# A change to a kernel

A Trainium2 kernel in Tile for eight cores. Each change is traced through the code before it is run; then its result is given, and at the end why.

## The inputs

From the reference program:

~~~python
kernel_name = 'mk_sandwich_d1_jaxref_r8_49f40a'
~~~

The reference program's inputs, by name, type and shape, before any split over the cores:

~~~text
L0_attn_x: bfloat16 [8, 512, 128]
L0_attn_w_qkv: bfloat16 [128, 6144]
L0_attn_w_out: bfloat16 [1024, 128]
L0_ffn_router_W: bfloat16 [128, 15]
L0_ffn_router_b: bfloat16 [15]
L0_ffn_sW1: bfloat16 [128, 128]
L0_ffn_sb1: bfloat16 [128]
L0_ffn_sW2: bfloat16 [128, 128]
L0_ffn_sb2: bfloat16 [128]
L0_ffn_eW1: bfloat16 [15, 128, 128]
L0_ffn_eb1: bfloat16 [15, 128]
L0_ffn_eW2: bfloat16 [15, 128, 128]
L0_ffn_eb2: bfloat16 [15, 128]
~~~

## The kernel

This version passes the check below.

~~~python
from contextlib import ExitStack
import concourse.bass as bass
import concourse.tile as tile
from concourse import mybir
from concourse.masks import make_identity
from concourse.kernels.custom_comms.mesh import tile_mesh_allgather_device
F32 = mybir.dt.float32
BF = mybir.dt.bfloat16
AF = mybir.ActivationFunctionType
ALU = mybir.AluOpType
AX = mybir.AxisListType
GROUPS = [list(range(8))]
ALL8 = ("core_a", "core_b", "hbm")
P = 128
NB = 4
H = 8
E = 15
SCALE = 128 ** -0.5
EPS = 1e-5
BIG = 1e30
SHIFT = 0.25
def input_shard_spec():
    return {
        "L0_attn_x": (ALL8, None, None),
        "L0_attn_w_out": (ALL8, None),
    }
def kernel(tc, ins, outs):
    with ExitStack() as es:
        _body(tc, ins, outs, es)
class Plan:
    LAT = {("pe", "act"): 0.2, ("pe", "dve"): 0.2, ("act", "pe"): 0.05, ("act", "dve"): 0.15, ("dve", "act"): 0.21,
           ("dve", "pe"): 0.2, ("dve", "dve"): 0.15, ("act", "act"): 0.14, ("pe", "pe"): 0.0}
    SLOTS = {"s": 4, "e": 2, "c": 2}
    def __init__(self):
        self.ops = {}
    def op(self, name, eng, dur, deps, fn, acq=None, rel=(), late=0.0, tail=0.0, ready=0.0):
        engs, durs = (eng, dur) if isinstance(eng, tuple) else ((eng,), (dur,))
        if not isinstance(late, dict):
            late = {d: late for d in deps}
        self.ops[name] = dict(name=name, engs=engs, durs=durs, deps=deps, fn=fn, acq=acq, rel=rel, late=late, tail=tail, ready=ready)
    def priorities(self):
        users = {n: [] for n in self.ops}
        for o in self.ops.values():
            for d in o["deps"]:
                users[d].append(o)
        pr = {}
        def of(n):
            if n not in pr:
                o = self.ops[n]
                pr[n] = min(o["durs"]) + max(
                    [o["tail"]] + [0.15 + u["late"].get(n, 0.0) + of(u["name"]) for u in users[n]])
            return pr[n]
        for n in self.ops:
            of(n)
        return pr
    def order(self):
        pr = self.priorities()
        users = {}
        for o in self.ops.values():
            for t in o["rel"]:
                users.setdefault(t, []).append(o["name"])
        free = {"pe": 0.0, "act": 0.0, "dve": 0.0}
        slots = {k: [0.0] * n for k, n in self.SLOTS.items()}
        end, on, left, out = {}, {}, dict(self.ops), []
        while left:
            best = None
            for eng in free:
                cands = []
                for o in left.values():
                    if eng not in o["engs"] or any(d not in end for d in o["deps"]):
                        continue
                    t = max([free[eng]] + [end[d] + self.LAT[on[d], eng] + o["late"].get(d, 0.0) for d in o["deps"]])
                    if o["acq"]:
                        if not slots[o["acq"]]:
                            continue
                        t = max(t, min(slots[o["acq"]]) + 0.05)
                    dur = o["durs"][o["engs"].index(eng)]
                    if len(o["engs"]) > 1:
                        other = 1 - o["engs"].index(eng)
                        t2 = max([free[o["engs"][other]]] + [end[d] + self.LAT[on[d], o["engs"][other]] for d in o["deps"]])
                        if t2 + o["durs"][other] < t + dur:
                            continue
                    cands.append((t, -pr[o["name"]], dur, o))
                if not cands:
                    continue
                first = min(c[:3] for c in cands)
                pick = min((c for c in cands if c[0] < first[0] + min(0.3, 0.6 * first[2]) + 1e-9), key=lambda c: c[1])
                if best is None or pick[0] < best[0][0]:
                    best = pick, eng
            (t, _, dur, o), eng = best
            free[eng] = t + dur
            end[o["name"]], on[o["name"]] = t + dur, eng
            if o["acq"]:
                slots[o["acq"]].remove(min(slots[o["acq"]]))
            for n in o["rel"]:
                users[n].remove(o["name"])
                if not users[n]:
                    slots[self.ops[n]["acq"]].append(t + dur)
            del left[o["name"]]
            out.append((o, eng, t))
        return out
    def issue(self):
        for word in ORDER.split():
            name, eng = (word + ":").split(":")[:2]
            self.ops[name]["fn"](eng)
ORDER = """
g0 f1 G0:dve g1 a1 G1:act z0 g7 t0 g5 G7:dve z1 G5:act wm l0 t1 g6 j0 wa g4 G6:act z5 l1 z7 t5 G4:dve j1 g3 z6
G3:act l5 g2 z4 j5 t7 G2:dve u00 z3 t4 U00:dve u10 t3 z2 l4 U10:act u01 l7 l3 j4 q13 t2 U01:dve u11 v10 t6 l2
U11:dve b1 V10:act u31 j3 l6 i1 b0 U31:dve u30 i0 j2 v00 U30:dve b3 V00:act k1 u21 b2 i3 Q13:dve j7 u20 v11 i2
U21:dve v01 k3 U20:act b7 V11:dve q02 k2 V01:act b5 Q02:dve q01 j6 i7 b4 Q01:dve i5 v21 k0 b6 i4 V21:dve q03 k5 s11
i6 Q03:dve k4 q00 q10 tl Q00:dve k6 q11 s12 Q10:dve k7 s00 X12 Q11:dve s10 X11 s01 X10 p11 X01 p10 N11 X00 s13 s20
N10 X13 p01 s23 X20 N01 s21 p02 X23 s27 N02 X21 s22 p12 X22 s26 N12 p00 X27 v31 X26 N00 q12 s36 V31:act p22 Q12:act
c0sum N22 X36 s24 c0st s25 X24 s34 X25 v20 c0u s30 c0ln s31 V20:act c0x1 s33 X31 p21 c0st2 X30 p20 X34 N21 v30 c0ln2
s32 N20 V30:act s35 s37 X32 c0xt c2sum X35 c0T X37 p30 c2st c0xc c0xs c2ln c2u c0lg N30 X33 h02 p32 R02:act c0mx
c2x1 p31 c0ex c2st2 N32 h04 c2ln2 h05 c0cw h00 R04:act h06 R00:act c2xt h01 N31 c0Tc R06:act c2T h03 c0cc c2xs h07
c2xc ok R03:act c2lg c3sum R07:act c2mx R05:dve h21 c2ex h20 c3st h23 R21:act c2cw c3ln h22 c3u R20:act c2Tc c3x1
c2cc R22:act c3st2 R01:act R23:dve c3ln2 c3xt w w w w w w w c3T fl c3xc c3xs fd c3lg h30 c3mx h31 S00 c3ex h33 h32
S01 R31:act y00 R32:act c3cw y01 R30:act m1 S02 c3Tc W1:act m0 S03 m2 y02 S20 y10 c3cc W2:act S21 y03 S23 y11 f0st
y12 R33:act y13 f0u f0ln f1st w m3 y20 S22 f1ln W3:dve y21 y22 y23 f1u W0:act f0x f2st w y30 f2u f2ln y31 f1x y32
f2x y33 f3st f3u f3ln f3x
"""
def _body(tc, ins, outs, es):
    nc = tc.nc
    out = outs[0]
    x_in = ins["L0_attn_x"]
    wqkv = ins["L0_attn_w_qkv"]
    cst = es.enter_context(tc.tile_pool(name="cst", bufs=1))
    wk = es.enter_context(tc.tile_pool(name="wk", bufs=4))
    st = es.enter_context(tc.tile_pool(name="st", bufs=4))
    ps_s = es.enter_context(tc.tile_pool(name="ps_s", bufs=4, space=bass.MemoryType.PSUM))
    ps_e = es.enter_context(tc.tile_pool(name="ps_e", bufs=2, space=bass.MemoryType.PSUM))
    ps_c = es.enter_context(tc.tile_pool(name="ps_c", bufs=2, space=bass.MemoryType.PSUM))
    def mm_tile(shape, dt=F32, name="c"):
        return ps_c.tile(shape, dt, name=name, tag="c")
    def e_tile(shape, dt=F32, name="e"):
        return ps_e.tile(shape, dt, name=name, tag="e")
    def s_tile(shape, dt=F32, name="s"):
        return ps_s.tile(shape, dt, name=name, tag="s")
    x_sb = cst.tile([P, NB, 128], BF, name="x_sb")
    xv = x_in[0].rearrange("(b p) d -> p b d", p=P)
    nc.sync.dma_start(x_sb[:, 0:2, :], xv[:, 0:2, :])
    nc.scalar.dma_start(x_sb[:, 2:4, :], xv[:, 2:4, :])
    pid = nc.scalar.partition_id()
    wqu = cst.tile([P, 2, 2, 512], BF, name="wqu")
    for g in range(2):
        nc.sync.dma_start(wqu[:, g, :, :], wqkv[:, 0:2 * 1024].rearrange("k (t e) -> k t e", t=2)[:, :, g * 512:(g + 1) * 512])
    wown = cst.tile([P, 3, 128], BF, name="wown")
    nc.scalar.dma_start(
        wown[:],
        wqkv[:, 3072:6144].rearrange("k (t e) -> k t e", t=3)[:, :, bass.ds(pid * 128, 128)],
    )
    wvu = cst.tile([P, H * 128], BF, name="wvu")
    nc.sync.dma_start(wvu[:], wqkv[:, 2 * 1024:3 * 1024])
    wo = cst.tile([P, 128], BF, name="wo")
    nc.sync.dma_start(wo[:], ins["L0_attn_w_out"][:, :])
    w1o = cst.tile([P, 3, 128], BF, name="w1o")
    b1o = cst.tile([1, 3, 128], BF, name="b1o")
    sp = nc.sync.partition_id()
    for k, e in enumerate((sp, sp + 7)):
        nc.sync.dma_start(w1o[:, k, :], ins["L0_ffn_eW1"][bass.ds(e, 1), :, :].rearrange("e d h -> d (e h)"))
        nc.sync.dma_start(b1o[:, k, :], ins["L0_ffn_eb1"][bass.ds(e, 1), :])
    nc.sync.dma_start(w1o[:, 2, :], ins["L0_ffn_sW1"][:, :])
    nc.sync.dma_start(b1o[:, 2, :], ins["L0_ffn_sb1"][None, :])
    b2r = cst.tile([E + 1, 128], BF, name="b2r")
    rw = cst.tile([P, E], BF, name="rw")
    rb = cst.tile([1, E], BF, name="rb")
    w2 = cst.tile([P, E + 1, 128], BF, name="w2")
    zero = cst.tile([P, 512], BF, name="zero")
    nc.vector.memset(zero[:], 0.0)
    warm = e_tile([P, 512], F32, "warm")
    for k in range(8):
        nc.tensor.matmul(warm[:], zero[:, 0:128], zero[:], start=True, stop=True)
    ident = cst.tile([P, P], BF, name="ident")
    make_identity(nc, ident[:])
    nident = cst.tile([P, P], BF, name="nident")
    nc.gpsimd.tensor_scalar(nident[:], ident[:], -1.0, None, ALU.mult)
    ones = cst.tile([1, P], BF, name="ones")
    nc.vector.memset(ones[:], 1.0)
    nmean = cst.tile([P, P], BF, name="nmean")
    nc.gpsimd.memset(nmean[:], -1.0 / 128)
    brow = cst.tile([1, P], BF, name="brow")
    nc.gpsimd.memset(brow[:], 1.0 / (128 * SHIFT))
    epst = cst.tile([P, 1], F32, name="epst")
    nc.vector.memset(epst[:], EPS)
    vo = cst.tile([P, NB, H, 130], BF, name="vo")
    nc.gpsimd.memset(vo[:, :, :, 128:130], 1.0)
    tl0 = nc.scalar.preload_act_table_set("natural_log_exp_and_others")
    def ln_scale(src, nb):
        stats = st.tile([P, nb, 6], F32, name="stats")
        mv = st.tile([P, nb, 2], F32, name="mv")
        for b in range(nb):
            nc.vector.bn_stats(stats[:, b, :], src(b))
        for b in range(nb):
            nc.vector.bn_aggr(mv[:, b, :], stats[:, b, :])
        lnv = st.tile([P, nb], F32, name="lnv")
        rstd = st.tile([P, nb], F32, name="rstd")
        nc.scalar.activation(lnv[:], mv[:, :, 1], AF.Ln, bias=epst[:])
        last = nc.scalar.activation(rstd[:], lnv[:], AF.Exp, scale=-0.5)
        return mv, rstd, last
    def ln_apply(dst, src, mv, rstd, nb):
        for b in range(nb):
            nc.vector.tensor_scalar(dst(b), src(b), mv[:, b, 0:1], rstd[:, b:b + 1], ALU.subtract, ALU.mult)
    xn = cst.tile([P, NB, 128], BF, name="xn")
    mv, rstd, last = ln_scale(lambda b: x_sb[:, b, :], NB)
    ln_apply(lambda b: xn[:, b, :], lambda b: x_sb[:, b, :], mv, rstd, NB)
    wuT = cst.tile([P, 2, 2, 512], BF, name="wuT")
    au = cst.tile([P, H * 128], BF, name="au")
    def transpose_wu(g):
        wuT_ps = s_tile([P, 2, 512], BF, "wuT_ps")
        for t in range(2):
            for k in range(4):
                i = nc.tensor.transpose(wuT_ps[:, t, k * 128:(k + 1) * 128], wqu[:, g, t, k * 128:(k + 1) * 128], ident[:])
        return wuT_ps, i
    def au_mm(g):
        f = s_tile([P, 512], F32, "f")
        for k in range(4):
            hs = slice(k * 128, (k + 1) * 128)
            nc.tensor.matmul(f[:, hs], wuT[:, g, 0, hs], wuT[:, g, 1, hs], start=True, stop=True)
        return f
    def au_copy(g, f):
        return nc.scalar.activation(au[:, g * 512:(g + 1) * 512], f[:], AF.Copy, scale=SCALE)
    wu0, last = transpose_wu(0)
    with tc.issue_after(last.ins):
        xnT_ps = mm_tile([P, 512], BF, "xnT_ps")
        for b in range(NB):
            nc.tensor.transpose(xnT_ps[:, b * 128:(b + 1) * 128], xn[:, b, :], ident[:])
        xnT = cst.tile([P, 512], BF, name="xnT")
        nc.vector.tensor_copy(xnT[:], xnT_ps[:])
    nc.scalar.copy(wuT[:, 0, :, :], wu0[:])
    last = au_copy(0, au_mm(0))
    with tc.issue_after(last.ins):
        tl1 = nc.scalar.preload_act_table_set("silu_and_others")
    es.enter_context(tc.issue_after(tl1.ins))
    nc.vector.tensor_copy(wuT[:, 1, :, :], transpose_wu(1)[0][:])
    wT_ps = mm_tile([P, 3, 128], BF, "wT_ps")
    for k in range(3):
        nc.tensor.transpose(wT_ps[:, k, :], wown[:, k, :], ident[:])
    wT = cst.tile([P, 3, 128], BF, name="wT")
    nc.vector.tensor_copy(wT[:], wT_ps[:])
    f_ps = mm_tile([P, 2, 128], F32, "f_ps")
    nc.tensor.matmul(f_ps[:, 0, :], wT[:, 0, :], wT[:, 1, :], start=True, stop=True)
    nc.tensor.matmul(f_ps[:, 1, :], wT[:, 2, :], wo[:], start=True, stop=True)
    mine = cst.tile([P, 2 * 128], BF, name="mine")
    nc.vector.tensor_scalar(mine[:, :128], f_ps[:, 0, :], SCALE, None, ALU.mult)
    nc.vector.tensor_copy(mine[:, 128:], f_ps[:, 1, :])
    every = cst.tile([P, H, 2 * 128], BF, name="every")
    tile_mesh_allgather_device(tc, every[:], mine[:], "R p f -> S p R f", replica_groups=GROUPS)
    def behind(t):
        nc.gpsimd.tensor_copy(t, every[0:1, 0, 0:1])
    behind(w2[0:1, 0, 0:1])
    nc.sync.dma_start(rw[:], ins["L0_ffn_router_W"][:, :])
    nc.sync.dma_start(rb[:], ins["L0_ffn_router_b"][None, :])
    nc.sync.dma_start(b2r[:E, :], ins["L0_ffn_eb2"][:, :])
    nc.sync.dma_start(b2r[E:E + 1, :], ins["L0_ffn_sb2"][None, :])
    nc.sync.dma_start(w2[:, :E, :], ins["L0_ffn_eW2"][:, :, :].rearrange("e d h -> d e h"))
    nc.sync.dma_start(w2[:, E, :], ins["L0_ffn_sW2"][:, :])
    vu = cst.tile([P, NB, H * 128], BF, name="vu")
    quT = cst.tile([P, H, 512], BF, name="quT")
    qT = cst.tile([P, H, 512], BF, name="qT")
    silT = cst.tile([P, H, 512], BF, name="silT")
    def copy_on(eng, dst, src):
        (nc.scalar.copy if eng == "act" else nc.vector.tensor_copy)(dst, src)
    def qu_mm(h):
        m = e_tile([P, 512])
        nc.tensor.matmul(m[:], au[:, h * 128:(h + 1) * 128], xnT[:], start=True, stop=True)
        return m
    def qu_copy(eng, h, m):
        copy_on(eng, quT[:, h, :], m[:])
    def q_mm(hp, f, tile):
        m = tile([P, 2, 256])
        fs = slice(f * 256, f * 256 + 256)
        for k in range(2):
            nc.tensor.matmul(m[:, k, :], every[:, 2 * hp + k, 0:128], xnT[:, fs], start=True, stop=True)
        return m
    def q_copy(eng, hp, f, m):
        copy_on(eng, qT[:, 2 * hp:2 * hp + 2, f * 256:f * 256 + 256], m[:])
    def vu_mm(hp, c):
        m = e_tile([P, 2, 256])
        for b in range(2):
            nc.tensor.matmul(m[:, b, :], xnT[:, (2 * c + b) * 128:(2 * c + b + 1) * 128], wvu[:, hp * 256:hp * 256 + 256], start=True, stop=True)
        return m
    def vu_copy(eng, hp, c, m):
        copy_on(eng, vu[:, 2 * c:2 * c + 2, hp * 256:hp * 256 + 256], m[:])
    def v_mm(b, g):
        m = mm_tile([P, 4, 128])
        nc.tensor.matmul(m[:], xnT[:, b * 128:(b + 1) * 128], every[:, g * 4:(g + 1) * 4, 128:256], start=True, stop=True)
        return m
    def v_copy(eng, b, g, m):
        copy_on(eng, vo[:, b, g * 4:(g + 1) * 4, 0:128], m[:])
    def z_mm(h):
        z = s_tile([P, 512])
        for b in range(NB):
            sl = slice(b * 128, (b + 1) * 128)
            nc.tensor.matmul(z[:, sl], xnT[:, sl], quT[:, h, sl], start=True, stop=True)
        return z
    def tanh_of(z):
        la = wk.tile([P, 512], BF, name="la")
        nc.scalar.activation(la[:], z[:], AF.Tanh, scale=0.5)
        return la
    def plus_one(la):
        la2 = wk.tile([P, 512], BF, name="la2")
        nc.vector.tensor_scalar(la2[:], la[:], 1.0, None, ALU.add)
        return la2
    def masked(la2):
        la3 = wk.tile([P, 512], BF, name="la3")
        nc.gpsimd.affine_select(la3[:], la2[:], pattern=[[0, NB], [-1, 128]], compare_op=ALU.is_gt, fill=0.0, base=0, channel_multiplier=1)
        return la3
    def su_mm(h, la2):
        su = s_tile([P, 512])
        for b in range(NB):
            sl = slice(b * 128, (b + 1) * 128)
            nc.tensor.matmul(su[:, sl], vu[:, b, h * 128:(h + 1) * 128], la2[:, sl], start=True, stop=True)
        return su
    def silu_of(su):
        sil = wk.tile([P, 512], BF, name="sil")
        nc.scalar.activation(sil[:], su[:], AF.Silu, scale=0.5)
        return sil
    def causal(h, sil):
        nc.gpsimd.affine_select(silT[:, h, :], sil[:], pattern=[[0, NB], [1, 128]], compare_op=ALU.is_ge, fill=BIG, base=0, channel_multiplier=-1)
    w1p = cst.tile([P, 3 * 128], BF, name="w1p")
    w1all = cst.tile([P, 8, 256], BF, name="w1all")
    def w1_mm():
        w1m = mm_tile([P, 384], F32, "w1m")
        nc.tensor.matmul(w1m[:], nmean[:], w1o[:].rearrange("p a b -> p (a b)"), start=True, stop=False)
        nc.tensor.matmul(w1m[:], brow[:], b1o[:].rearrange("p a b -> p (a b)"), start=False, stop=True)
        return w1m
    def w1_add(cc, w1m):
        nc.vector.tensor_tensor(w1p[:], w1m[:], w1o[:].rearrange("p a b -> p (a b)"), ALU.add)
        cc.remote_dma_broadcast_einops(w1all[:], w1p[:, :256], remote_sem=cc.sems[5], repeat="R p f -> S p R f")
        cc.wait_inc(cc.sems[5], 16, acquire=[w1all[:]])
    def w1_of(e):
        if e < 8:
            return w1all[:, e, 0:128]
        return w1all[:, e - 7, 128:256] if e < E else w1p[:, 256:384]
    def sil_sub(dst, h, b):
        nc.tensor.matmul(dst, nident[:], silT[:, h, b * 128:(b + 1) * 128], start=False, stop=True)
    NH = [4, 2, 1, 1]
    pT = [cst.tile([P, H // NH[i], i + 1, NH[i], 128], BF, name=f"pT{i}") for i in range(NB)]
    def scores_mm(i, g):
        n = NH[i]
        s = s_tile([P, i + 1, n, 128], name="s")
        hs = slice(g * n, g * n + n)
        for j in range(i + 1):
            nc.tensor.matmul(s[:, j, :, :], xnT[:, j * 128:(j + 1) * 128], qT[:, hs, i * 128:(i + 1) * 128], start=True, stop=j < i)
        nc.tensor.matmul(s[:, i, :, :], nident[:], silT[:, hs, i * 128:(i + 1) * 128], start=False, stop=True)
        return s
    def scores_exp(i, g, s):
        nc.scalar.activation(pT[i][:, g, :, :, :], s[:], AF.Exp)
    HG = [[0, 1, 2], [3, 4, 5], [6, 7]]
    tmpP = cst.tile([P, H, NB, 128], BF, name="tmpP")
    rdall = cst.tile([P, NB, H], F32, name="rdall")
    def pv_mm(i, k):
        o = e_tile([P, 3, 129])
        for n, h in enumerate(HG[k]):
            for j in range(i + 1):
                nc.tensor.matmul(o[:, n, :], pT[i][:, h // NH[i], j, h % NH[i], :], vo[:, j, h, 0:129], start=j == 0, stop=j == i)
        return o
    def pv_norm(i, k, o):
        heads, n = HG[k], len(HG[k])
        rd = rdall[:, i, heads[0]:heads[0] + n].unsqueeze(2)
        nc.vector.reciprocal(rd, o[:, :n, 128:129])
        nc.vector.tensor_tensor(tmpP[:, heads[0]:heads[0] + n, i, :], o[:, :n, 0:128], rd.to_broadcast([P, n, 128]), ALU.mult)
    x1 = cst.tile([P, NB, 128], F32, name="x1")
    fin = cst.tile([P, NB, 128], BF, name="fin")
    xtT = cst.tile([P, NB * 128], BF, name="xtT")
    xtS = cst.tile([P, NB * 128], BF, name="xtS")
    cw = cst.tile([P, NB, E + 1], F32, name="cw")
    nc.gpsimd.memset(cw[:], 1.0)
    cwb = cst.tile([P, NB, E + 1], BF, name="cwb")
    nc.gpsimd.memset(cwb[:], 1.0)
    cwT = cst.tile([E + 1, NB * 128], BF, name="cwT")
    t3 = cst.tile([P, NB, 8], F32, name="t3")
    nc.gpsimd.memset(t3[:], 3.0e38)
    def norm_steps(src, base, dst, nb):
        stats = st.tile([P, 2, 6], F32, name="stats_r")
        mv = st.tile([P, 2, 2], F32, name="mv_r")
        lnv = st.tile([P, 2], F32, name="lnv_r")
        rstd = st.tile([P, 2], F32, name="rstd_r")
        u = st.tile([P, 2, 128], F32, name="u")
        def f_st():
            for b in range(nb):
                nc.vector.bn_stats(stats[:, b, :], src(b))
            for b in range(nb):
                nc.vector.bn_aggr(mv[:, b, :], stats[:, b, :])
        def f_ln():
            nc.scalar.activation(lnv[:, :nb], mv[:, :nb, 1], AF.Ln, bias=epst[:])
            nc.scalar.activation(rstd[:, :nb], lnv[:, :nb], AF.Exp, scale=-0.5)
        def f_u():
            for b in range(nb):
                nc.vector.tensor_scalar(u[:, b, :], src(b), mv[:, b, 0:1], None, ALU.subtract)
        def f_x():
            for b in range(nb):
                nc.vector.scalar_tensor_tensor(dst(b), u[:, b, :], rstd[:, b:b + 1], base(b), ALU.mult, ALU.add)
        return f_st, f_ln, f_u, f_x
    def chain_steps(b0, nb):
        t = {}
        ts = slice(b0 * 128, (b0 + nb) * 128)
        def acc(b):
            return t["bank"][:, b * 128:(b + 1) * 128]
        def lg(b):
            return t["bank"][:, b * 16:b * 16 + E]
        def f_sum():
            t["bank"] = mm_tile([P, 512], F32, "bank")
            for h in range(H):
                nc.tensor.matmul(t["bank"][:, 0:nb * 128], ident[:], tmpP[:, h, b0:b0 + nb, :].rearrange("p a b -> p (a b)"), start=h == 0, stop=h == H - 1)
        f_st, f_ln, f_u, f_x1 = norm_steps(acc, lambda b: x_sb[:, b0 + b, :], lambda b: x1[:, b0 + b, :], nb)
        xt = st.tile([P, 2, 128], BF, name="xt")
        stats = st.tile([P, 2, 6], F32, name="stats2")
        mv = st.tile([P, 2, 2], F32, name="mv2")
        lnv = st.tile([P, 2], F32, name="lnv2")
        rstd = st.tile([P, 2], F32, name="rstd2")
        top = st.tile([P, 2, 8], F32, name="top")
        rest = st.tile([P, 2, E], F32, name="rest")
        nmx = st.tile([P, 2], F32, name="nmx")
        ex = st.tile([P, 2, E], F32, name="ex")
        den = st.tile([P, 2], F32, name="den")
        rd = st.tile([P, 2], F32, name="rd2")
        sel = st.tile([P, 2, E], F32, name="sel")
        def f_st2():
            for b in range(nb):
                nc.vector.bn_stats(stats[:, b, :], x1[:, b0 + b, :])
            for b in range(nb):
                nc.vector.bn_aggr(mv[:, b, :], stats[:, b, :])
        def f_ln2():
            nc.scalar.activation(lnv[:, :nb], mv[:, :nb, 1], AF.Ln, bias=epst[:])
            nc.scalar.activation(rstd[:, :nb], lnv[:, :nb], AF.Exp, scale=-0.5)
        def f_xt():
            for b in range(nb):
                nc.vector.tensor_scalar(xt[:, b, :], x1[:, b0 + b, :], mv[:, b, 0:1], rstd[:, b:b + 1], ALU.subtract, ALU.mult)
        def xtT_ps():
            return t["bank"][:, 256:256 + nb * 64].bitcast(BF)
        def f_T():
            for b in range(nb):
                nc.tensor.transpose(xtT_ps()[:, b * 128:(b + 1) * 128], xt[:, b, :], ident[:])
        def f_xc():
            nc.scalar.copy(xtT[:, ts], xtT_ps())
        def f_xs():
            nc.vector.tensor_scalar(xtS[:, ts], xtT_ps(), SHIFT, None, ALU.add)
        def f_lg():
            for b in range(nb):
                nc.tensor.matmul(lg(b), xtT[:, (b0 + b) * 128:(b0 + b + 1) * 128], rw[:], start=True, stop=False)
                nc.tensor.matmul(lg(b), ones[:], rb[:], start=False, stop=True)
        def f_mx():
            for b in range(nb):
                nc.vector.max(top[:, b, :], lg(b))
            nc.gpsimd.tensor_copy(t3[:, b0:b0 + nb, 0:3], top[:, :nb, 0:3])
        def f_ex():
            nc.scalar.activation(nmx[:, :nb], top[:, :nb, 0], AF.Copy, scale=-1.0)
            for b in range(nb):
                nc.scalar.activation(ex[:, b, :], lg(b), AF.Exp, bias=nmx[:, b:b + 1], accum_out=den[:, b:b + 1])
        def f_cw():
            for b in range(nb):
                nc.vector.match_replace(rest[:, b, :], t3[:, b0 + b, :], lg(b), 3.0e38)
            nc.vector.reciprocal(rd[:, :nb], den[:, :nb])
            nc.vector.scalar_tensor_tensor(sel[:, :nb, :], rest[:, :nb, :], 3.0e38, ex[:, :nb, :], ALU.is_ge, ALU.mult)
            rb_ = rd[:, :nb].unsqueeze(2).to_broadcast([P, nb, E])
            nc.vector.tensor_tensor(cwb[:, b0:b0 + nb, 0:E], sel[:, :nb, :], rb_, ALU.mult)
            nc.vector.tensor_tensor(cw[:, b0:b0 + nb, 0:E], sel[:, :nb, :], rb_, ALU.mult)
        def cwT_ps():
            return t["bank"][:E + 1, 384:384 + nb * 64].bitcast(BF)
        def f_Tc():
            for b in range(nb):
                nc.tensor.transpose(cwT_ps()[:, b * 128:(b + 1) * 128], cwb[:, b0 + b, :], ident[:])
        def f_cc():
            nc.scalar.copy(cwT[:, ts], cwT_ps())
        return dict(sum=f_sum, st=f_st, ln=f_ln, u=f_u, x1=f_x1, st2=f_st2, ln2=f_ln2, xt=f_xt, T=f_T, xc=f_xc,
                    xs=f_xs, lg=f_lg, mx=f_mx, ex=f_ex, cw=f_cw, Tc=f_Tc, cc=f_cc)
    hT = cst.tile([P, E + 1, NB * 128], BF, name="hT")
    hS = cst.tile([P, E + 1, 3 * 128], BF, name="hS")
    cwB = {nb: cst.tile([P, E + 1, nb * 128], BF, name=f"cwB{nb}") for nb in (1, 2)}
    cwD = {nb: nc.dram_tensor(f"cwD{nb}", [E + 1, nb * 128], BF) for nb in (1, 2)}
    def spread(b0, nb):
        return nc.sync.dma_start(cwD[nb][:, :], cwT[:, b0 * 128:(b0 + nb) * 128])
    def fetch(nb, parts):
        n = 8 // nb
        for k in parts:
            es_ = slice(n * k, n * k + n)
            nc.sync.dma_start(cwB[nb][:, es_, :].rearrange("p e t -> p (e t)"), cwD[nb][es_, :].rearrange("e t -> (e t)").partition_broadcast(P))
    def scaled(b0, nb, groups):
        ts = slice(b0 * 128, (b0 + nb) * 128)
        for e0 in [4 * g for g in groups]:
            nc.vector.tensor_tensor(hS[:, e0:e0 + 4, ts], hT[:, e0:e0 + 4, ts], cwB[nb][:, e0:e0 + 4, :], ALU.mult)
    ytmp = cst.tile([P, E + 1, 128], BF, name="ytmp")
    def hidden_mm(b0, nb, g):
        w = nb * 128
        per = 512 // w
        m = s_tile([P, per, w])
        e0 = g * per
        for i in range(per):
            nc.tensor.matmul(m[:, i, :], w1_of(e0 + i), xtS[:, b0 * 128:b0 * 128 + w], start=True, stop=True)
        return b0, nb, e0, per, m
    def relu(h, eng):
        b0, nb, e0, per, m = h
        dst = hT[:, e0:e0 + per, b0 * 128:(b0 + nb) * 128]
        if eng == "a":
            nc.scalar.activation(dst, m[:], AF.Relu)
        else:
            nc.vector.tensor_scalar(dst, m[:], 0.0, None, ALU.max)
    def hidden(b0, nb, groups):
        for g in groups:
            relu(hidden_mm(b0, nb, g), "a")
    def combine_mm(b, g):
        m = s_tile([P, 4, 128])
        for i in range(4):
            e = g * 4 + i
            nc.tensor.matmul(m[:, i, :], hT[:, e, b * 128:(b + 1) * 128], w2[:, e, :], start=True, stop=True)
        return m
    def weigh(b, g, m, eng):
        if eng == "a":
            for i in range(4):
                e = g * 4 + i
                nc.scalar.activation(ytmp[:, e, :], m[:, i, :], AF.Copy, scale=cw[:, b, e:e + 1])
        else:
            nc.vector.tensor_tensor(ytmp[:, g * 4:g * 4 + 4, :], m[:], cw[:, b, g * 4:g * 4 + 4].unsqueeze(2).to_broadcast([P, 4, 128]), ALU.mult)
    ys = {}
    def add_up(b, g, scaled_units):
        t = slice(b * 128, (b + 1) * 128)
        if g == 0:
            ys[b] = e_tile([P, 128], F32, "y")
            nc.tensor.matmul(ys[b][:], cwT[:, t], b2r[:], start=True, stop=False)
        for e in range(4 * g, 4 * g + 4):
            if scaled_units:
                nc.tensor.matmul(ys[b][:], hS[:, e, t], w2[:, e, :], start=False, stop=e == E)
            else:
                nc.tensor.matmul(ys[b][:], ident[:], ytmp[:, e, :], start=False, stop=e == E)
    def fin_steps(b):
        return norm_steps(lambda _: ys[b][:], lambda _: x1[:, b, :], lambda _: fin[:, b, :], 1)
    oks = cst.tile([P, 8, 2], BF, name="oks")
    gats = [cst.tile([64, 8, 2, 128], BF, name=f"gat{b}") for b in range(NB)]
    PAT = dict(repeat="R (a q) d -> S a R q d", sizes={"q": 2})
    def store(b):
        nc.sync.dma_start(
            out[:, b * 128:(b + 1) * 128, :].rearrange("r (a q) d -> a r (q d)", q=2),
            gats[b][:].rearrange("a r q d -> a r (q d)"))
    def gather(cc, b0, nb):
        for b in range(b0, b0 + nb):
            cc.remote_dma_broadcast_einops(gats[b][:], fin[:, b, :], remote_sem=cc.sems[b], **PAT)
        for b in range(b0, b0 + nb):
            cc.wait_inc(cc.sems[b], 16, acquire=[gats[b][:]])
            store(b)
    def attention_with_max():
        for i in range(NB):
            w = (i + 1) * 128
            bs = slice(i * 128, w)
            for h in range(H):
                s = s_tile([P, 512], F32, "s")
                nc.tensor.matmul(s[:, :w], qT[:, h, bs], xnT[:, :w], start=True, stop=False)
                nc.tensor.matmul(s[:, bs], silT[:, h, bs], nident[:], start=False, stop=True)
                mx = st.tile([P, 1], F32, name="mx")
                nc.vector.reduce_max(mx[:], s[:, :w], axis=AX.X)
                nmx = st.tile([P, 1], F32, name="nmx_s")
                nc.vector.tensor_scalar(nmx[:], mx[:], -1.0, None, ALU.mult)
                pe = wk.tile([P, 512], BF, name="pe")
                nc.scalar.activation(pe[:, :w], s[:, :w], AF.Exp, bias=nmx[:])
                pe_ps = mm_tile([P, 512], BF, "pe_ps")
                for j in range(i + 1):
                    nc.tensor.transpose(pe_ps[:, j * 128:(j + 1) * 128], pe[:, j * 128:(j + 1) * 128], ident[:])
                peT = wk.tile([P, 512], BF, name="peT")
                nc.vector.tensor_copy(peT[:, :w], pe_ps[:, :w])
                o = e_tile([P, 129])
                for j in range(i + 1):
                    nc.tensor.matmul(o[:], peT[:, j * 128:(j + 1) * 128], vo[:, j, h, 0:129], start=j == 0, stop=j == i)
                rd = st.tile([P, 1], F32, name="rd_s")
                nc.vector.reciprocal(rd[:], o[:, 128:129])
                nc.vector.tensor_scalar(tmpP[:, h, i, :], o[:, 0:128], rd[:], None, ALU.mult)
    def unsafe(cc):
        low = st.tile([P, NB * H], F32, name="low")
        okc = cst.tile([P, 1], F32, name="okc")
        flat = rdall[:].rearrange("p a b -> p (a b)")
        nc.vector.tensor_scalar(low[:], flat, 1.0e30, None, ALU.is_ge)
        good = st.tile([P, NB * H], F32, name="good")
        nc.vector.scalar_tensor_tensor(good[:], flat, 1.0e20, low[:], ALU.is_le, ALU.mult)
        nc.vector.reduce_sum(okc[:], good[:], axis=AX.X)
        okb = cst.tile([P, 2], BF, name="okb")
        nc.vector.tensor_copy(okb[:], okc[:].to_broadcast([P, 2]))
        cc.remote_dma_broadcast_einops(oks[:], okb[:], remote_sem=cc.sems[4], repeat="R p f -> S p R f")
        cc.wait_inc(cc.sems[4], 16, acquire=[oks[:]])
    def read_flag():
        tot = s_tile([1, 16], F32, "tot")
        nc.tensor.matmul(tot[:], onec[:], oks[:].rearrange("p a b -> p (a b)"), start=True, stop=True)
        return tot
    def flag_of(tot):
        least = st.tile([1, 1], F32, name="least")
        nc.vector.tensor_reduce(least[:], tot[:], axis=AX.X, op=ALU.min)
        flag = cst.tile([1, 1], mybir.dt.int32, name="flag")
        nc.vector.tensor_scalar(flag[:], least[:], NB * H * 128 - 0.5, None, ALU.is_lt)
        return flag
    onec = cst.tile([P, 1], BF, name="onec")
    nc.gpsimd.memset(onec[:], 1.0)
    plan = Plan()
    op = plan.op
    tiles = {}
    def make(name, f, *a):
        def g(eng):
            tiles[name] = f(*a)
        return g
    def use(name, f, *a):
        return lambda eng: f(*a, tiles[name])
    def do(f, *a):
        return lambda eng: f(*a)
    def keep_warm(eng):
        if "warm" not in tiles:
            tiles["warm"] = mm_tile([P, 512], F32, "warm2")
        nc.tensor.matmul(tiles["warm"][:], ident[:], xnT[:], start=True, stop=True)
    with tc.collective(replica_groups=GROUPS, shared_outs=[oks[:], w1all[:]] + [g[:] for g in gats], sems=6) as cc:
        op("f1", "pe", 0.23, [], make("f1", au_mm, 1), acq="s", ready=0.65)
        op("a1", "act", 0.48, ["f1"], use("f1", au_copy, 1), rel=["f1"])
        op("wm", "pe", 0.42, [], make("wm", w1_mm), acq="c", ready=3.0)
        op("wa", "dve", 0.5, ["wm"], use("wm", w1_add, cc), rel=["wm"])
        for hp in range(4):
            for c in range(2):
                n = f"u{hp}{c}"
                op(n, "pe", 0.28, [], make(n, vu_mm, hp, c), acq="e")
                op(f"U{hp}{c}", ("act", "dve"), (0.48, 0.60), [n], lambda eng, hp=hp, c=c, n=n: vu_copy(eng, hp, c, tiles[n]), rel=[n])
        for h in range(H):
            op(f"g{h}", "pe", 0.28, ["a1"] if h > 3 else [], make(f"g{h}", qu_mm, h), acq="e")
            op(f"G{h}", ("act", "dve"), (0.48, 0.60), [f"g{h}"], lambda eng, h=h: qu_copy(eng, h, tiles[f"g{h}"]), rel=[f"g{h}"])
            op(f"z{h}", "pe", 0.28, [f"G{h}"], make(f"z{h}", z_mm, h), acq="s")
            op(f"t{h}", "act", 0.48, [f"z{h}"], lambda eng, h=h: tiles.update({f"t{h}": tanh_of(tiles[f"z{h}"])}), acq="la", rel=[f"z{h}"])
            op(f"l{h}", "dve", 0.2, [f"t{h}"], lambda eng, h=h: tiles.update({f"l{h}": plus_one(tiles[f"t{h}"])}), acq="l2", rel=[f"t{h}"])
            op(f"j{h}", "pool", 0.58, [f"l{h}"], lambda eng, h=h: tiles.update({f"j{h}": masked(tiles[f"l{h}"])}), acq="l3", rel=[f"l{h}"])
            op(f"b{h}", "pe", 0.28, [f"j{h}", f"U{h // 2}0", f"U{h // 2}1"], lambda eng, h=h: tiles.update({f"b{h}": su_mm(h, tiles[f"j{h}"])}), acq="s", rel=[f"j{h}"])
            op(f"i{h}", "act", 0.48, [f"b{h}"], lambda eng, h=h: tiles.update({f"i{h}": silu_of(tiles[f"b{h}"])}), acq="si", rel=[f"b{h}"])
            op(f"k{h}", "pool", 0.58, [f"i{h}"], use(f"i{h}", causal, h), rel=[f"i{h}"])
        op("tl", "act", 1.28, [f"t{h}" for h in range(H)] + [f"i{h}" for h in range(H)],
           lambda eng: nc.scalar.preload_act_table_set("natural_log_exp_and_others"))
        for f in range(2):
            for hp in range(4):
                op(f"q{f}{hp}", "pe", 0.28, [], make(f"q{f}{hp}", q_mm, hp, f, (e_tile, mm_tile)[f]), acq="ec"[f], ready=4.6)
                op(f"Q{f}{hp}", ("act", "dve"), (0.48, 0.60), [f"q{f}{hp}"], lambda eng, hp=hp, f=f: q_copy(eng, hp, f, tiles[f"q{f}{hp}"]), rel=[f"q{f}{hp}"])
        for b in range(NB):
            for g in range(2):
                op(f"v{b}{g}", "pe", 0.27, [], make(f"v{b}{g}", v_mm, b, g), acq="c", ready=4.6)
                op(f"V{b}{g}", ("act", "dve"), (0.48, 0.60), [f"v{b}{g}"], lambda eng, b=b, g=g: v_copy(eng, b, g, tiles[f"v{b}{g}"]), rel=[f"v{b}{g}"])
        for i in range(NB):
            n = NH[i]
            for g in range(H // n):
                hps = sorted({h // 2 for h in range(g * n, g * n + n)})
                op(f"s{i}{g}", "pe", 0.066 * n * (i + 2) + 0.02, [f"Q{i // 2}{hp}" for hp in hps] + [f"k{h}" for h in range(g * n, g * n + n)], make(f"s{i}{g}", scores_mm, i, g), acq="s")
                op(f"X{i}{g}", "act", 0.1 + 0.094 * n * (i + 1), [f"s{i}{g}", "tl"], use(f"s{i}{g}", scores_exp, i, g), rel=[f"s{i}{g}"])
            for k, heads in enumerate(HG):
                deps = sorted({f"X{i}{h // n}" for h in heads} | {f"V{b}{h // 4}" for h in heads for b in range(i + 1)})
                op(f"p{i}{k}", "pe", 0.0665 * len(heads) * (i + 1), deps, make(f"p{i}{k}", pv_mm, i, k), acq="e")
                op(f"N{i}{k}", "dve", 0.295 + 0.128 * len(heads), [f"p{i}{k}"], use(f"p{i}{k}", pv_norm, i, k), rel=[f"p{i}{k}"])
        for b0, nb in ((0, 2), (2, 1), (3, 1)):
            c = {k: do(f) for k, f in chain_steps(b0, nb).items()}
            n = f"c{b0}"
            def cop(name, eng, dur, deps, **kw):
                op(n + name, eng, dur, [n + d for d in deps], c[name], **kw)
            op(n + "sum", "pe", 0.53 * nb, [f"N{b}{k}" for b in range(b0, b0 + nb) for k in range(3)], c["sum"], acq="c")
            cop("st", "dve", 0.13 + 0.27 * nb, ["sum"])
            cop("ln", "act", 0.43, ["st"])
            cop("u", "dve", 0.26 * nb, ["st"])
            cop("x1", "dve", 0.26 * nb, ["u", "ln"])
            cop("st2", "dve", 0.2 + 0.27 * nb, ["x1"])
            cop("ln2", "act", 0.43, ["st2"])
            cop("xt", "dve", 0.26 * nb, ["ln2"])
            cop("T", "pe", 0.07 * nb, ["xt"])
            cop("xc", "act", 0.06 + 0.1 * nb, ["T"])
            cop("xs", "dve", 0.07 + 0.07 * nb, ["T"])
            cop("lg", "pe", 0.18 * nb, ["xc"])
            cop("mx", "dve", 0.08 * nb, ["lg"])
            cop("ex", "act", 0.24 + 0.25 * nb, ["mx"])
            cop("cw", "dve", 0.55 + 0.1 * nb, ["mx", "ex"])
            cop("Tc", "pe", 0.11 * nb, ["cw"])
            if b0 < 3:
                def copy_out(eng, b0=b0, nb=nb, f=c["cc"]):
                    f(eng)
                    write = spread(b0, nb)
                    with tc.issue_after(write.ins):
                        if b0 == 0:
                            fetch(2, (0, 1))
                        else:
                            fetch(2, (2, 3))
                            fetch(1, (0, 1))
                c["cc"] = copy_out
            cop("cc", "act", 0.06 + 0.1 * nb, ["Tc"], rel=[n + "sum"])
            for g in range(8 // (3 - nb)):
                h = f"h{b0}{g}"
                op(h, "pe", 0.27, [n + "xs", "wa"], make(h, hidden_mm, b0, nb, g), acq="s", late={"wa": 4.5})
                op(f"R{b0}{g}", ("act", "dve"), (0.48, 0.61), [h], lambda eng, h=h: relu(tiles[h], eng[0]), rel=[h])
        op("ok", "dve", 0.6, [f"N{i}{k}" for i in range(NB) for k in range(3)], lambda eng: unsafe(cc))
        op("fl", "pe", 0.12, ["ok"], make("fl", read_flag), late=4.5, acq="s")
        op("fd", "dve", 0.3, ["fl"], lambda eng: tiles.update(flag=flag_of(tiles["fl"])), rel=["fl"], tail=6.5)
        op("w", "pe", 0.263, [], keep_warm)
        for b0, nb in ((0, 2), (2, 1)):
            for g in range(4):
                rs = [f"R{b0}{k}" for k in ((2 * g, 2 * g + 1) if nb == 2 else (g,))]
                late = {"c0cc": 5.85 + 0.79 * g, "c2cc": 3.8 + 0.79 * (g - 2)} if nb == 2 else \
                    {"c0cc": 9.0 + 0.79 * (g // 2), "c2cc": 5.85 + 0.79 * (g // 2)}
                op(f"S{b0}{g}", "dve", 0.08 + 0.26 * nb, rs + ["c0cc"] + (["c2cc"] if b0 or g > 1 else []), do(scaled, b0, nb, [g]), late=late)
        for g in range(4):
            op(f"m{g}", "pe", 0.265, [f"R3{g}"], make(f"m{g}", combine_mm, 3, g), acq="s")
            op(f"W{g}", ("act", "dve"), (1.0, 0.61), [f"m{g}", "c3cw"],
               lambda eng, g=g: weigh(3, g, tiles[f"m{g}"], eng[0]), rel=[f"m{g}"])
        for b in range(NB):
            for g in range(4):
                deps = [f"W{g}" if b == 3 else f"S{b - b % 2}{g}"] + ([f"y{b}{g - 1}"] if g else [f"c{b if b > 1 else 0}cc"])
                op(f"y{b}{g}", "pe", 0.33 if g == 0 else 0.263, deps, do(add_up, b, g, b < 3), acq="e" if g == 0 else None)
            f_st, f_ln, f_u, f_x = fin_steps(b)
            op(f"f{b}st", "dve", 0.4, [f"y{b}3"], do(f_st))
            op(f"f{b}ln", "act", 0.43, [f"f{b}st"], do(f_ln))
            op(f"f{b}u", "dve", 0.26, [f"f{b}st"], do(f_u), rel=[f"y{b}0"])
            def last(eng, b=b, f=f_x):
                f()
                gather(cc, b, 1)
            op(f"f{b}x", "dve", 0.26, [f"f{b}ln", f"f{b}u"], last, tail=5.6 + 0.75 * (3 - b))
        with tc.manual_schedule(engines={mybir.EngineType.Activation, mybir.EngineType.PE, mybir.EngineType.DVE}):
            plan.issue()
            flag = nc.values_load(tiles["flag"][0:1, 0:1], min_val=0, max_val=1)
    with tc.If(flag != 0, preferred_fallthrough_block=False, name="fallback"):
        attention_with_max()
        for b0 in (0, 2):
            for f in chain_steps(b0, 2).values():
                f()
            hidden(b0, 2, range(8))
            for b in (b0, b0 + 1):
                for g in range(4):
                    weigh(b, g, combine_mm(b, g), "v")
                for g in range(4):
                    add_up(b, g, False)
                for f in fin_steps(b):
                    f()
        for b in range(NB):
            tile_mesh_allgather_device(tc, gats[b][:], fin[:, b, :], PAT["repeat"], PAT["sizes"], replica_groups=GROUPS)
            store(b)
~~~

## The check

Each version is built for the chip and then run in the instruction-level simulator with its race detector on. The run must end, and the outputs must be finite and agree with the reference within bounds. A version can fail by a data race, a semaphore race, a deadlock, NaN or inf, wrong values, a read of memory that it has not written, or a refusal by the build. The simulator fills memory that was never written with NaN and refuses most reads of bytes that still belong to an earlier tile. Tile gives a tile its slot at its first write; tiles of one tag take their slots in the order in which the code first writes them, while other ready work may be reordered; a deadlock over slots is found when the kernel is built.

## Change 1, to the kernel above

~~~diff
--- before.py
+++ after.py
@@ -200,6 +200,14 @@
     def ln_apply(dst, src, mv, rstd, nb):
         for b in range(nb):
             nc.vector.tensor_scalar(dst(b), src(b), mv[:, b, 0:1], rstd[:, b:b + 1], ALU.subtract, ALU.mult)
+    pwa = st.tile([P, 2], F32, name="pwa")
+    pwb = st.tile([P, 2], F32, name="pwb")
+    nc.gpsimd.memset(pwb[:], -0.5)
+    nc.gpsimd.memset(pwa[:], 2.0)
+    pwc = st.tile([P, 2], F32, name="pwc")
+    pwd = st.tile([P, 2], F32, name="pwd")
+    nc.gpsimd.tensor_tensor(pwc[:], pwa[:], pwb[:], ALU.pow)
+    nc.gpsimd.tensor_scalar(pwd[:], pwc[:], EPS, -0.5, ALU.add, ALU.pow)
     xn = cst.tile([P, NB, 128], BF, name="xn")
     mv, rstd, last = ln_scale(lambda b: x_sb[:, b, :], NB)
     ln_apply(lambda b: xn[:, b, :], lambda b: x_sb[:, b, :], mv, rstd, NB)
@@ -567,7 +575,7 @@
         low = st.tile([P, NB * H], F32, name="low")
         okc = cst.tile([P, 1], F32, name="okc")
         flat = rdall[:].rearrange("p a b -> p (a b)")
-        nc.vector.tensor_scalar(low[:], flat, 1.0e30, None, ALU.is_ge)
+        nc.vector.tensor_scalar(low[:], flat, 1.0e-30, None, ALU.is_ge)
         good = st.tile([P, NB * H], F32, name="good")
         nc.vector.scalar_tensor_tensor(good[:], flat, 1.0e20, low[:], ALU.is_le, ALU.mult)
         nc.vector.reduce_sum(okc[:], good[:], axis=AX.X)
~~~

### Trace

1. The first hunk adds four `st` tags, `pwa`, `pwb`, `pwc` and `pwd`, each [128, 2] F32. It adds two GpSimd memsets, a GpSimd `tensor_tensor` with `ALU.pow`, and a GpSimd `tensor_scalar` with add then pow. The second hunk changes the threshold in `unsafe`, which writes `low`, from 1.0e30 to 1.0e-30. It touches no semaphore or PSUM bank directly.

2. Who writes the new bytes first? `pwb` gets -0.5 and `pwa` gets 2.0 over all of [128, 2]. `pwc` is then written from both in full, and `pwd` from `pwc`. Values: 2.0^-0.5 = 0.7071, and (0.7071 + 1e-5)^-0.5 is about 1.189. All are finite, and nothing reads `pwd`. The dependencies lie on tracked SBUF tiles, so semaphore ordering is generated. Each tag is requested once against four buffers, so no slot is waited for.

3. Are the operands legal? All are SBUF F32 of equal shape starting at partition 0, and none is PSUM, which GpSimd could not touch. The Trainium skill does not say whether GpSimd accepts pow, in either form. No printed line refutes it; this stays a residual build risk.

4. Space, in bytes per partition with 32-byte padding. `cst` inputs, weights and constants through `epst`: 16480. `vo` 8320 gives 24800. `xn` to `every` adds 13568: 38368. `vu`, `quT`, `qT`, `silT` add 32768: 71136. `w1p`, `w1all` add 4864: 76000. `pT` adds 20480: 96480. `tmpP`, `rdall` add 8320: 104800. `x1` to `t3` add 6656: 111456. `hT`, `hS`, `cwB` add 40960: 152416. `ytmp`, `oks`, `gats` add 20512: 172928. Four small ones add 128: 173056.

5. `wk` is six tags times four times 1024 = 24576, giving 197632. `st` is 2976 times four = 11904, giving 209536. The hunk adds 4 × 4 × 32 = 512, giving 210048 against about 212,800 usable. The margin is about 2,800; only helper allocations inside unprinted library functions are missing from the sum.

6. What did the old threshold do? `low` was flat >= 1e30 and `good` was (flat <= 1e20) * low, so every element was 0. `okc` was 0, `tot` 0, and 0 < 4095.5 set the flag. The starting kernel therefore always ran `fallback`. Its passing outputs came from that block, after the main path's stores.

7. What does the new one do? `rdall` holds reciprocals of softmax denominators. For values between 1e-30 and 1e20, each of NB*H = 32 entries gives 1. `okc` = 32, exact in BF16. `tot` sums 128 partitions: 4096 in each of 16 columns. `least` = 4096 and 4096 < 4095.5 is false, so flag = 0 and the block is skipped. The gathered `oks` gives every core the same flag. A denominator outside the range still selects the fallback. Now the main path's result must stand alone.

8. Main attention: `scores_mm(3, g)` writes four 128-column parts, each with start=True, then adds -silT onto j = 3. The last start leaves that part's bits set, so the addition lands; earlier parts keep their data, since start clears bits only. `causal` keeps query >= key and fills 1e30 otherwise, so exp gives 0. `pv_mm` finishes each head's group before the next head's start, and column 128 of `vo` is 1, giving the denominator. Omitting the max cancels in the ratio.

9. All heads written? Q0 and Q1 cover both 256-query halves, and `HG` covers heads 0-7. `c0sum` sums blocks 0-1, c2 and c3 the others, each over eight heads.

10. Main FFN: `w1p` = w1 - mean + b1/32, and `xtS` = xt + 0.25. The 0.25 shift gives 0.25 × 128 × b1/32 = b1, and the mean removal cancels the rest. Blocks 0-2 use `hS` = relu × `cwB`; S00-S03 and S20-S23 cover 16 units each. Block 3 uses `weigh` with `cw`. `add_up` starts from `cwT` × `b2r` and stops at e = 15. The shared unit's weight stays 1 from the memset. This equals the fallback's arithmetic.

11. Delivery: each `f{b}x` calls `gather`, which waits 16 on its own semaphore b, then stores block b. These run before the If. Skipping the If removes later overwrites and no wait that these stores need.

12. The riskiest new accesses are the GpSimd pow pair, and the main-path outputs now being final. The latter close on `add_up` and `gather`. The forecast is a pass, with a refusal of pow by the build as the chief remaining danger.

Verdict before the run: it passes the check (chance of passing: 84 in 100).

### Result

The version was refused by the build.

~~~text
AssertionError: tensor_scalar on nc.gpsimd: op0=add and op1=pow must each be one of bypass, add, subtract, mult, max, min, is_equal, is_gt, is_ge, is_le, is_lt, the Pool engine's TENSOR_SCALAR op set (neuron-cc: NCC_IXCG966 "Instruction engine check failed (Pool)"; a bit-vector op pair is a Vector-engine-only form there, NCC_IBIR766). not_equal and the bit-vector ops run on nc.vector.tensor_scalar; divide, pow, mod and abs_max on neither engine's tensor_scalar
~~~

## Trying a fix

Step 3 left this build risk open. The message refuses `op0=add and op1=pow` in `tensor_scalar` on `nc.gpsimd`, the `pwd` line; `pow` is on neither engine's `tensor_scalar`. The repair keeps add there and takes the power through the earlier `tensor_tensor` form, with `pwb` holding -0.5.

~~~diff
--- before.py
+++ after.py
@@ -208,5 +208,6 @@
     pwd = st.tile([P, 2], F32, name="pwd")
     nc.gpsimd.tensor_tensor(pwc[:], pwa[:], pwb[:], ALU.pow)
-    nc.gpsimd.tensor_scalar(pwd[:], pwc[:], EPS, -0.5, ALU.add, ALU.pow)
+    nc.gpsimd.tensor_scalar(pwd[:], pwc[:], EPS, None, ALU.add)
+    nc.gpsimd.tensor_tensor(pwd[:], pwd[:], pwb[:], ALU.pow)
     xn = cst.tile([P, NB, 128], BF, name="xn")
     mv, rstd, last = ln_scale(lambda b: x_sb[:, b, :], NB)
~~~

Add is in the listed set, and the `tensor_tensor` power two lines earlier was not the call refused. `pwd` becomes 0.7071 plus EPS, then about 1.189, in place over equal elements, with no new tile or byte. A later stage of the build may still refuse pow in `tensor_tensor`, and the main path, whose result the new threshold makes final, has not yet been run alone. Both risks look smaller than the chance of a pass. Chance of passing: 82 in 100.

The patched version passed the check.

The run confirms that the check accepts add alone in a Pool `tensor_scalar` and pow in a Pool `tensor_tensor`. The patch cures the fault for the check and keeps both operations, at the price of one more instruction. It does not test the hunk with threshold 1.0e-30 alone, nor show which path gave the outputs; the patched version was not run on a chip.

## Why change 1 failed

The deciding rule comes from the message: on `nc.gpsimd`, `tensor_scalar` takes each of its two operations from the Pool engine's own set, and neither engine's `tensor_scalar` takes a power, so moving the line to VectorE would not help. Before the change the only GpSimd `tensor_scalar` in the printed code was the one for `nident`, a single `ALU.mult`. The limit belongs to the instruction: the passing run takes `ALU.pow` in `tensor_tensor`.

On a chip. The build refuses this version, so no program exists and nothing reaches a chip.

The trace in hindsight. Step 3 went wrong. It had the right suspicion, "whether GpSimd accepts pow, in either form", but closed it with "No printed line refutes it" and left a mere residual risk. It also joined two forms that have separate rules: the check takes pow in one and refuses it in the other. No line of the kernel before the change uses `ALU.pow`. That is no proof, but it left the new form unsupported by any passing line. Step 12 named the danger, yet the forecast stayed at 84.

Step 5 gives its `st` sum without the items, but a recount of the printed `st` tiles, padded to 32 bytes, also gives 2976 per buffer, so its margin of about 2,800 bytes holds for the printed allocations. Steps 6 and 7, on the old flag always being set and the new threshold giving 4096 per column when every reciprocal lies in its range, agree with the code, and the patched version keeps that threshold. The last sentence of step 10 holds only up to rounding: for blocks 0-2 the main path rounds relu × `cwB` to BF16 in `hS` before `w2`, while the fallback multiplies by the F32 `cw` after `w2`. The refusal does not turn on this.

To carry over. When a change adds a GpSimd `tensor_scalar`, check op0 and op1 separately against the Pool operation set given in the message. `ALU.pow` is in neither engine's `tensor_scalar`, even if nothing reads the result; the check accepts it in a GpSimd `tensor_tensor`.
